# A change to a kernel

A Trainium2 kernel in Tile for eight cores. Each change is traced through the code before it is run; then its result is given, and at the end why.

## The reference

~~~python
import numpy as np
import jax
import jax.numpy as jnp
def _softmax(x, axis=-1):
    return jax.nn.softmax(x, axis=axis)
def _gelu(x):
    return jax.nn.gelu(x, approximate=True)
def _silu(x):
    return jax.nn.silu(x)
def _sigmoid(x):
    return jax.nn.sigmoid(x)
def _layernorm(x, axis=-1, eps=1e-05):
    m = jnp.mean(x, axis=axis, keepdims=True)
    v = jnp.var(x, axis=axis, keepdims=True)
    return (x - m) / jnp.sqrt(v + eps)
def _scatter_add(tgt, idx, src, axis=0):
    return tgt.at[idx].add(src)
def _segment_sum(src, seg, n):
    return jax.ops.segment_sum(src, seg, n)
kernel_name = 'mk_prb_d1_jaxref_r8_49c55d'
def setup_float32(seed: int=0):
    np.random.seed(seed)
    _w = jnp.asarray
    def _L0_attn_setup():
        import jax, jax.numpy as jnp
        import numpy as np
        D_MODEL = 256
        HEADS = 16
        HEAD_DIM = D_MODEL // HEADS
        key = jax.random.key(0)
        k1, k2, k3 = jax.random.split(key, 3)
        B, S = (1, 256)
        x = jax.random.normal(k1, (B, S, D_MODEL), dtype=jnp.float32)
        Wqkv_w = jax.random.normal(k2, (D_MODEL + 2 * HEAD_DIM, D_MODEL), dtype=jnp.float32) * D_MODEL ** (-0.5)
        Wqkv_b = jnp.zeros((D_MODEL + 2 * HEAD_DIM,), dtype=jnp.float32)
        out_w = jax.random.normal(k3, (D_MODEL, D_MODEL), dtype=jnp.float32) * D_MODEL ** (-0.5)
        out_b = jnp.zeros((D_MODEL,), dtype=jnp.float32)
        return {'x': x, 'Wqkv_w': Wqkv_w, 'Wqkv_b': Wqkv_b, 'out_w': out_w, 'out_b': out_b}
    _L0_attn_in = _L0_attn_setup()
    def _L0_ffn_setup():
        import jax, jax.numpy as jnp
        import numpy as np
        D_MODEL = 256
        FFN_HIDDEN = 256
        N_EXPERTS = 16
        TOP_K = 4
        key = jax.random.key(0)
        k1, k2, k3, k4, k5 = jax.random.split(key, 5)
        scale = 1.0 / np.sqrt(D_MODEL)
        x = jax.random.normal(k1, (2, 512, D_MODEL), dtype=jnp.float32)
        w_router = jax.random.normal(k2, (N_EXPERTS, D_MODEL), dtype=jnp.float32) * scale
        w_gate = jax.random.normal(k3, (N_EXPERTS, D_MODEL, FFN_HIDDEN), dtype=jnp.float32) * scale
        w_up = jax.random.normal(k4, (N_EXPERTS, D_MODEL, FFN_HIDDEN), dtype=jnp.float32) * scale
        w_down = jax.random.normal(k5, (N_EXPERTS, FFN_HIDDEN, D_MODEL), dtype=jnp.float32) * (1.0 / np.sqrt(FFN_HIDDEN))
        return {'x': x, 'w_router': w_router, 'w_gate': w_gate, 'w_up': w_up, 'w_down': w_down}
    _L0_ffn_in = _L0_ffn_setup()
    _d = {'L0_attn_x': _L0_attn_in['x'], 'L0_attn_Wqkv_w': _L0_attn_in['Wqkv_w'], 'L0_attn_Wqkv_b': _L0_attn_in['Wqkv_b'], 'L0_attn_out_w': _L0_attn_in['out_w'], 'L0_attn_out_b': _L0_attn_in['out_b'], 'L0_ffn_w_router': _L0_ffn_in['w_router'], 'L0_ffn_w_gate': _L0_ffn_in['w_gate'], 'L0_ffn_w_up': _L0_ffn_in['w_up'], 'L0_ffn_w_down': _L0_ffn_in['w_down']}
    _x0 = _d['L0_attn_x']
    _d['L0_attn_x'] = jax.random.normal(jax.random.fold_in(jax.random.key(0), 1), (8, 256, 256), dtype=_x0.dtype)
    del _x0
    return _d
def reference_float32(L0_attn_x, L0_attn_Wqkv_w, L0_attn_Wqkv_b, L0_attn_out_w, L0_attn_out_b, L0_ffn_w_router, L0_ffn_w_gate, L0_ffn_w_up, L0_ffn_w_down):
    def _L0_attn_ref(x, Wqkv_w, Wqkv_b, out_w, out_b):
        import jax, jax.numpy as jnp
        import numpy as np
        D_MODEL = 256
        HEADS = 16
        HEAD_DIM = D_MODEL // HEADS
        B, S, _ = x.shape
        qkv = jnp.einsum('bsd,ed->bse', x, Wqkv_w) + Wqkv_b
        q = qkv[..., :D_MODEL]
        k = qkv[..., D_MODEL:D_MODEL + HEAD_DIM]
        v = qkv[..., D_MODEL + HEAD_DIM:]
        q = q.reshape(B, S, HEADS, HEAD_DIM)
        scale = 1.0 / np.sqrt(HEAD_DIM)
        scores = jnp.einsum('bqhd,bkd->bhqk', q, k) * scale
        min_val = jnp.finfo(scores.dtype).min
        causal = jnp.tril(jnp.ones((S, S), dtype=bool))
        scores = jnp.where(causal[None, None], scores, min_val)
        attn = jax.nn.softmax(scores, axis=-1)
        ctx = jnp.einsum('bhqk,bkd->bqhd', attn, v)
        ctx = ctx.reshape(B, S, D_MODEL)
        out = jnp.einsum('bsd,ed->bse', ctx, out_w) + out_b
        return out
    def _L0_ffn_ref(x, w_router, w_gate, w_up, w_down):
        import jax, jax.numpy as jnp
        import numpy as np
        D_MODEL = 256
        FFN_HIDDEN = 256
        N_EXPERTS = 16
        TOP_K = 4
        B, S, D = x.shape
        xt = x.reshape(-1, D)
        logits = jnp.einsum('td,ed->te', xt, w_router)
        probs = jax.nn.softmax(logits, axis=-1)
        top_w, top_e = jax.lax.top_k(probs, TOP_K)
        top_w = top_w / jnp.sum(jnp.abs(top_w), axis=-1, keepdims=True)
        out = jnp.zeros_like(xt)
        for e in range(N_EXPERTS):
            coeff = jnp.sum(jnp.where(top_e == e, top_w, 0.0), axis=-1)
            h = jax.nn.silu(xt @ w_gate[e]) * (xt @ w_up[e])
            out = out + coeff[:, None] * (h @ w_down[e])
        return out.reshape(B, S, D)
    x = L0_attn_x
    xn = _layernorm(x, axis=-1)
    x = x + _L0_attn_ref(xn, L0_attn_Wqkv_w, L0_attn_Wqkv_b, L0_attn_out_w, L0_attn_out_b) + _L0_ffn_ref(xn, L0_ffn_w_router, L0_ffn_w_gate, L0_ffn_w_up, L0_ffn_w_down)
    return x
_drawn_inputs = setup_float32
def setup_float32(seed=0):
    import zlib
    import numpy as np
    out = dict(_drawn_inputs(seed))
    spreads = {'L0_attn_Wqkv_b': (0.0, 0.1), 'L0_attn_out_b': (0.0, 0.1)}
    factors = {}
    for name, (base, spread) in spreads.items():
        noise = np.random.default_rng([zlib.crc32(name.encode()), seed]).standard_normal(out[name].shape)
        drawn = base * np.exp(spread * noise) if base else spread * noise
        out[name] = jnp.asarray(drawn.astype(out[name].dtype))
    for name, factor in factors.items():
        out[name] = (out[name] * factor).astype(out[name].dtype)
    return out
def setup_inputs():
    return {k: jnp.asarray(v).astype(jnp.bfloat16) for k, v in setup_float32(0).items()}
def reference(**inputs):
    out = reference_float32(**{k: v.astype(jnp.float32) for k, v in inputs.items()})
    return jax.tree.map(lambda v: v.astype(jnp.bfloat16), out)
~~~

## The kernel

This version passes the check below.

~~~python
from concourse import mybir
import concourse.bass as bass
from concourse.masks import make_identity
from concourse.replica_groups import get_cc_xor_peer_info
ACT = mybir.ActivationFunctionType
OP = mybir.AluOpType
ET = mybir.EngineType
BF = mybir.dt.bfloat16
F32 = mybir.dt.float32
U32 = mybir.dt.uint32
ALL8 = ("core_a", "core_b", "hbm")
NE = 16
N_TANH = 6
N_SPLIT = 5
AHEAD = {7: (10, 11), 8: (12, 13), 9: (14,), 10: (15,)}
NEAR, FAR = range(1, 4), range(4, 8)
ARRIVALS = ((0, range(1, 8)), (1, NEAR), (1, FAR))
def input_shard_spec():
    return {"L0_attn_x": (ALL8, None, None)}
def route_to_rank0(arm, rank):
    first = arm.logical - arm.logical % 8
    return get_cc_xor_peer_info(first + rank, rank, node_id_4=arm.node_id_4)
def arrivals_at_rank0(arm, ranks):
    return sum(route_to_rank0(arm, r).peer_dma_mask.bit_count() for r in ranks)
def kernel(tc, ins, outs):
    nc = tc.nc
    out = outs[0]
    x = ins["L0_attn_x"]
    wqkv, bqkv = ins["L0_attn_Wqkv_w"], ins["L0_attn_Wqkv_b"]
    wo, bo = ins["L0_attn_out_w"], ins["L0_attn_out_b"]
    wr = ins["L0_ffn_w_router"]
    wg, wu, wd = ins["L0_ffn_w_gate"], ins["L0_ffn_w_up"], ins["L0_ffn_w_down"]
    with (
        tc.tile_pool(name="const", bufs=1) as cp,
        tc.tile_pool(name="work", bufs=3) as wp,
        tc.tile_pool(name="safe", bufs=1) as sp,
        tc.tile_pool(name="ps", bufs=6, space=bass.MemoryType.PSUM) as ps,
        tc.tile_pool(name="psacc", bufs=1, space=bass.MemoryType.PSUM) as pacc,
    ):
        def bank(shape, dt=F32):
            return ps.tile(shape, dt, name="bank", tag="bank")
        x_sb = cp.tile([128, 2, 256], BF, name="x_sb")
        nc.sync.dma_start(out=x_sb[:], in_=x[0].rearrange("(n p) d -> p n d", p=128))
        wq_sb = cp.tile([128, 2, 256], BF, name="wq_sb")
        nc.sync.dma_start(out=wq_sb[:], in_=wqkv[0:256, :].rearrange("(n p) d -> p n d", p=128))
        wkv_sb = cp.tile([32, 256], BF, name="wkv_sb")
        wr_sb = cp.tile([16, 256], BF, name="wr_sb")
        b_row = cp.tile([1, 288], BF, name="b_row")
        W = {}
        wo_sb = cp.tile([128, 2, 256], BF, name="wo_sb")
        groups = [(0, 1), (1, 2), (2, 4), (4, 6), (6, 8), (8, 10), (10, 12), (12, 14), (14, 16)]
        for a, b in groups:
            for nm, src in (("g", wg), ("u", wu), ("d", wd)):
                t = cp.tile([128, b - a, 2, 256], BF, name=f"w{nm}{a}")
                nc.sync.dma_start(out=t[:], in_=src[a:b].rearrange("e (k p) h -> p e k h", p=128))
                for e in range(a, b):
                    W[nm, e] = t[:, e - a]
                if (nm, a) == ("g", 0):
                    nc.sync.dma_start(out=wkv_sb[:], in_=wqkv[256:288, :])
            if a == 2:
                nc.sync.dma_start(out=wo_sb[:], in_=wo[:, :].rearrange("(n p) d -> p n d", p=128))
        warm = cp.tile([128, 256], BF, name="warm")
        nc.vector.memset(warm[:], 0.0)
        ident = cp.tile([128, 128], BF, name="ident")
        bo_rows = cp.tile([128, 256], BF, name="bo_rows")
        with tc.manual_schedule(engines={ET.Pool, ET.Activation}):
            make_identity(nc, ident[:])
            nc.gpsimd.dma_start(out=wr_sb[:], in_=wr[:, :])
            nc.gpsimd.dma_start(out=b_row[:], in_=bqkv[:].rearrange("(o e) -> o e", o=1))
            nc.gpsimd.dma_start(out=bo_rows[:], in_=bo[:].rearrange("(o e) -> o e", o=1).broadcast_to([128, 256]))
            nc.scalar.preload_act_table_set("sqrt_and_others")
        ones = cp.tile([128, 128], BF, name="ones")
        nc.vector.memset(ones[:], 1.0)
        k_row = cp.tile([1, 8, 16], BF, name="k_row")
        halves = cp.tile([1, 2, 4, 32], BF, name="halves")
        nc.vector.memset(halves[:], 0.0)
        for b in range(2):
            nc.vector.memset(halves[:, b, :, 16 * b : 16 * b + 16], 1.0)
        wqT = cp.tile([128, 2, 256], BF, name="wqT")
        wkT = cp.tile([128, 2, 8, 16], BF, name="wkT")
        lg = cp.tile([128, 2, 20], F32, name="lg")
        nc.vector.memset(lg[:], 3.0e38)
        c = cp.tile([128, 2, 4, 32], BF, name="c")
        nc.gpsimd.memset(c[:], 0.0)
        V = cp.tile([128, 2, 17], BF, name="V")
        nc.gpsimd.memset(V[:, :, 16:17], 1.0)
        st = cp.tile([128, 2, 6], F32, name="st")
        mv = cp.tile([128, 2, 2], F32, name="mv")
        std = cp.tile([128, 2], F32, name="std")
        rstd = cp.tile([128, 2], F32, name="rstd")
        eps = cp.tile([128, 1], F32, name="eps")
        nc.gpsimd.memset(eps[:], 1e-5)
        xb = cp.tile([128, 2, 256], F32, name="xb")
        xn = cp.tile([128, 2, 256], BF, name="xn")
        xT = cp.tile([128, 2, 256], BF, name="xT")
        xnT = cp.tile([128, 2, 256], BF, name="xnT")
        wrT = cp.tile([128, 2, 16], BF, name="wrT")
        wvT = cp.tile([128, 2, 16], BF, name="wvT")
        bcol = cp.tile([128, 5], F32, name="bcol")
        k1col = cp.tile([128, 1], F32, name="k1col")
        w1 = cp.tile([128, 16], F32, name="w1")
        m8 = cp.tile([128, 2, 8], F32, name="m8")
        rep = cp.tile([128, 2, 20], F32, name="rep")
        nb = cp.tile([128, 2], F32, name="nb")
        ex = cp.tile([128, 2, 16], F32, name="ex")
        mk = cp.tile([128, 2, 16], F32, name="mk")
        em = cp.tile([128, 2, 16], F32, name="em")
        sm = cp.tile([128, 2], F32, name="sm")
        rs = cp.tile([128, 2], F32, name="rs")
        cT = cp.tile([128, 256], BF, name="cT")
        qT = cp.tile([128, 2, 256], BF, name="qT")
        kT = cp.tile([128, 2, 256], BF, name="kT")
        P0 = cp.tile([128, 16, 256], BF, name="P0")
        P1 = cp.tile([128, 16, 128], BF, name="P1")
        ctx = cp.tile([128, 2, 256], BF, name="ctx")
        Z = cp.tile([128, 2, 16], F32, name="Z")
        flag = cp.tile([1, 1], F32, name="flag")
        woT = cp.tile([128, 2, 256], BF, name="woT")
        ctxT = cp.tile([128, 2, 256], BF, name="ctxT")
        acc = [pacc.tile([128, 256], F32, name=f"acc{n}") for n in range(2)]
        ct_ps = acc[0][:].bitcast(BF)[:, 0:256]
        G, H, S, CB, XC = {}, {}, {}, {}, {}
        def transposes(src, ks=(0, 1)):
            t = bank([128, 2, 256], BF)
            for k in ks:
                for n in range(2):
                    nc.tensor.transpose(t[:, k, n * 128 : (n + 1) * 128], src[:, n, k * 128 : (k + 1) * 128], ident[:])
            return t
        def keep_warm(count, n=64):
            for _ in range(count):
                nc.tensor.matmul(acc[0][:, 0:n], lhsT=warm[:, 0:128], rhs=warm[:, 0:n], start=True, stop=True)
        def layer_norm():
            for n in range(2):
                nc.vector.bn_stats(out=st[:, n], in_=x_sb[:, n])
            for n in range(2):
                nc.vector.bn_aggr(out=mv[:, n], in_=st[:, n])
            nc.scalar.activation(std[:], mv[:, :, 1], ACT.Sqrt, bias=eps[:])
            nc.vector.tensor_copy(xT[:], xT_ps[:])
            nc.vector.reciprocal(rstd[:], std[:])
            for n in range(2):
                nc.vector.tensor_scalar(
                    out=xn[:, n], in0=x_sb[:, n], scalar1=mv[:, n, 0:1], scalar2=rstd[:, n : n + 1],
                    op0=OP.subtract, op1=OP.mult,
                )
        def transpose_xn(n):
            b = bank([128, 2, 128], BF)
            for k in range(2):
                nc.tensor.transpose(b[:, k], xn[:, n, k * 128 : (k + 1) * 128], ident[:])
            (nc.vector.tensor_copy if n else nc.scalar.copy)(xnT[:, :, n * 128 : n * 128 + 128], b[:])
        def q_weights(m):
            tp = bank([128, 2, 128], BF)
            for k in range(2):
                nc.tensor.transpose(tp[:, k], wq_sb[:, m, k * 128 : (k + 1) * 128], ident[:])
            return lambda: nc.vector.tensor_copy(wqT[:, :, 128 * m : 128 * m + 128], tp[:])
        def kv_weights():
            tp = bank([128, 2, 32], BF)
            for k in range(2):
                nc.tensor.transpose(tp[:, k], wkv_sb[:, k * 128 : (k + 1) * 128], ident[0:32, 0:32])
            def copies():
                nc.scalar.copy(wkT[:], tp[:, :, 0:16].unsqueeze(2).broadcast_to([128, 2, 8, 16]))
                nc.scalar.copy(wvT[:], tp[:, :, 16:32])
            return copies
        def bias_columns():
            bps = bank([128, 5])
            rows = [b_row[:, 0:128], b_row[:, 128:256], k_row[:].rearrange("p i r -> p (i r)")]
            rows += [halves[:, b].rearrange("p i r -> p (i r)") for b in range(2)]
            for j, row in enumerate(rows):
                nc.tensor.matmul(bps[:, j : j + 1], lhsT=row, rhs=ones[0:1, 0:1], start=True, stop=True)
            nc.vector.tensor_copy(bcol[:], bps[:])
            nc.vector.tensor_tensor(out=k1col[:], in0=bcol[:, 2:3], in1=bcol[:, 4:5], op=OP.mult)
        def router_weights():
            tp = bank([128, 2, 16], BF)
            for k in range(2):
                nc.tensor.transpose(tp[:, k], wr_sb[:, k * 128 : (k + 1) * 128], ident[0:16, 0:16])
            return lambda: nc.vector.tensor_copy(wrT[:], tp[:])
        def logits():
            l_ps = bank([128, 3, 16])
            for n in range(2):
                for k in range(2):
                    nc.tensor.matmul(l_ps[:, n], lhsT=xT[:, k, n * 128 : (n + 1) * 128], rhs=wrT[:, k], start=k == 0, stop=k == 1)
            for k in range(2):
                nc.tensor.matmul(l_ps[:, 2], lhsT=ones[:], rhs=wrT[:, k], start=k == 0, stop=k == 1)
            return l_ps
        def router_logits(l_ps):
            for n in range(2):
                nc.vector.scalar_tensor_tensor(out=lg[:, n, 0:16], in0=w1[:], scalar=mv[:, n, 0:1], in1=l_ps[:, n], op0=OP.mult, op1=OP.add)
        def top4():
            nc.vector.scalar_tensor_tensor(out=nb[:], in0=m8[:, :, 4], scalar=-1.0, in1=rstd[:], op0=OP.mult, op1=OP.mult)
            for n in range(2):
                nc.scalar.activation(ex[:, n], lg[:, n, 0:16], ACT.Exp, bias=nb[:, n : n + 1], scale=rstd[:, n : n + 1])
        def top4_mask():
            for n in range(2):
                nc.vector.match_replace(out=rep[:, n], in_to_replace=m8[:, n], in_values=lg[:, n], imm_value=-3.0e38)
            nc.vector.tensor_tensor(out=mk[:], in0=rep[:, :, 0:16], in1=lg[:, :, 0:16], op=OP.not_equal)
        def weights_of_experts():
            for n in range(2):
                nc.vector.scalar_tensor_tensor(out=em[:, n], in0=ex[:, n], scalar=1.0, in1=mk[:, n], op0=OP.mult, op1=OP.mult, accum_out=sm[:, n : n + 1])
            nc.vector.reciprocal(rs[:], sm[:])
            for n in range(2):
                nc.vector.tensor_scalar(
                    out=c[:, n, :, 0:16], in0=em[:, n].unsqueeze(1).broadcast_to([128, 4, 16]), scalar1=rs[:, n : n + 1], scalar2=None, op0=OP.mult
                )
        def transpose_c():
            for n in range(2):
                nc.tensor.transpose(ct_ps[:, n * 128 : n * 128 + 128], c[:, n].rearrange("p g e -> p (g e)"), ident[:])
        def coeff_rows():
            nc.vector.tensor_copy(cT[:], ct_ps)
        def coeff(e):
            cb = wp.tile([128, 256], BF, name="cb", bufs=8)
            nc.vector.stream_shuffle(out=cb[:].bitcast(U32), in_=cT[:].bitcast(U32), mask=[e] * 32)
            CB[e] = cb
        def scaled_x(e):
            if e not in CB:
                coeff(e)
            xc = wp.tile([128, 2, 256], BF, name="xc", bufs=8)
            nc.gpsimd.tensor_tensor(out=xc[:], in0=xnT[:], in1=CB[e][:].unsqueeze(1).broadcast_to([128, 2, 256]), op=OP.mult)
            XC[e] = xc
        def gate_up(e, between=None):
            g, u = bank([128, 2, 256]), bank([128, 2, 256])
            for dst, nm, src in ((g, "g", xnT), (u, "u", XC.get(e, xnT))):
                for m in range(2):
                    for k in range(2):
                        nc.tensor.matmul(dst[:, m], lhsT=W[nm, e][:, k, m * 128 : m * 128 + 128], rhs=src[:, k], start=k == 0, stop=k == 1)
                if between and nm == "g":
                    between()
            G[e] = (g, u)
        def glu(e, post=None):
            g, u = G[e]
            s = wp.tile([128, 2, 256], BF, name="s")
            h = wp.tile([128, 2, 256], BF, name="h", bufs=5)
            if e < N_TANH:
                a = wp.tile([128, 2, 256], BF, name="a")
                nc.scalar.activation(s[:], g[:], ACT.Tanh, scale=0.5)
                nc.vector.scalar_tensor_tensor(out=a[:], in0=s[:], scalar=1.0, in1=g[:], op0=OP.add, op1=OP.mult)
                if post:
                    post()
                nc.vector.scalar_tensor_tensor(out=h[:], in0=u[:], scalar=0.5, in1=a[:], op0=OP.mult, op1=OP.mult)
            else:
                nc.scalar.activation(s[:], g[:], ACT.Silu)
                nc.vector.tensor_tensor(out=h[:], in0=s[:], in1=u[:], op=OP.mult)
            H[e] = h
        def scale_h(e):
            hc = wp.tile([128, 2, 256], BF, name="hc")
            nc.vector.tensor_tensor(out=hc[:], in0=H[e][:], in1=CB[e][:].unsqueeze(1).broadcast_to([128, 2, 256]), op=OP.mult)
            H[e] = hc
        def down(e):
            for n in range(2):
                for k in range(2):
                    nc.tensor.matmul(acc[n][:], lhsT=H[e][:, k, n * 128 : n * 128 + 128], rhs=W["d", e][:, k], start=e == 0 and k == 0, stop=False)
        def gate_up_half(e, n):
            t = slice(n * 128, n * 128 + 128)
            gu = bank([128, 2, 2, 128])
            gu = [gu[:, 0], gu[:, 1]] if (e, n) != (NE - 1, 1) else [bank([128, 2, 128])[:] for _ in range(2)]
            for q, (nm, src) in enumerate((("g", xnT), ("u", XC[e]))):
                for m in range(2):
                    for k in range(2):
                        nc.tensor.matmul(gu[q][:, m], lhsT=W[nm, e][:, k, m * 128 : m * 128 + 128], rhs=src[:, k, t], start=k == 0, stop=k == 1)
            s = wp.tile([128, 2, 128], BF, name="s2", bufs=4)
            h = wp.tile([128, 2, 128], BF, name="h2", bufs=6)
            nc.scalar.activation(s[:], gu[0], ACT.Silu)
            nc.vector.tensor_tensor(out=h[:], in0=s[:], in1=gu[1], op=OP.mult)
            H[e, n] = h
        def down_half(e, n):
            for k in range(2):
                nc.tensor.matmul(acc[n][:], lhsT=H[e, n][:, k], rhs=W["d", e][:, k], start=False, stop=e == NE - 1 and k == 1)
        def key_proj():
            k_ps = bank([128, 256])
            for k in range(2):
                nc.tensor.matmul(k_ps[:], lhsT=wkT[:, k].rearrange("p i r -> p (i r)"), rhs=xnT[:, k], start=k == 0, stop=k == 1)
            return k_ps
        def value_proj():
            v_ps = bank([128, 2, 16])
            for n in range(2):
                for k in range(2):
                    nc.tensor.matmul(v_ps[:, n], lhsT=xnT[:, k, n * 128 : (n + 1) * 128], rhs=wvT[:, k], start=k == 0, stop=False)
                nc.tensor.matmul(v_ps[:, n], lhsT=ones[0:1, :], rhs=b_row[:, 272:288], start=False, stop=True)
            nc.scalar.copy(V[:, :, 0:16], v_ps[:])
        def keys():
            nc.vector.tensor_scalar(out=kT[:, 0], in0=k_ps[:], scalar1=bcol[:, 2:3], scalar2=bcol[:, 3:4], op0=OP.add, op1=OP.mult)
            nc.scalar.activation(kT[:, 1], k_ps[:], ACT.Identity, bias=k1col[:], scale=bcol[:, 4:5])
        def q_proj(m):
            for k in range(2):
                nc.tensor.matmul(acc[m][:], lhsT=wqT[:, k, 128 * m : 128 * m + 128], rhs=xnT[:, k], start=k == 0, stop=k == 1)
        def queries(m):
            nc.scalar.activation(qT[:, m], acc[m][:], ACT.Identity, bias=bcol[:, m : m + 1])
        def scores(rnd, half):
            sps = [bank([128, 512]) for _ in range(2)]
            blocks = [(m, b) for m in ((rnd,) if rnd < 2 else (0, 1)) for b in range(2)]
            keys, queries = (slice(0, 128), slice(0, 256)) if rnd < 2 else (slice(128, 256), slice(128, 256))
            w = 512 // len(blocks)
            for c0, (m, b) in enumerate(blocks):
                for i in range(2):
                    r = slice(64 * half + 32 * i, 64 * half + 32 * i + 32)
                    nc.tensor.matmul(sps[i][:, c0 * w : c0 * w + w], lhsT=kT[r, b, keys], rhs=qT[r, m, queries], start=True, stop=True)
            S[rnd, half] = sps
        def exps(rnd, half):
            if rnd < 2:
                o = P0[:, 8 * rnd + 4 * half : 8 * rnd + 4 * half + 4]
                d = o[:, :, 0:128]
                for i in range(2):
                    nc.scalar.activation(o[:, 2 * i : 2 * i + 2], S[rnd, half][i][:].rearrange("p (b q) -> p b q", b=2), ACT.Exp, scale=0.25)
                nc.gpsimd.affine_select(out=d, in_=d, pattern=[[0, 4], [1, 128]], compare_op=OP.is_ge, fill=0.0, base=0, channel_multiplier=-1)
            else:
                o = P1[:, 8 * half : 8 * half + 8]
                for i in range(2):
                    nc.scalar.activation(o[:, 4 * i : 4 * i + 4], S[rnd, half][i][:].rearrange("p (j q) -> p j q", j=4), ACT.Exp, scale=0.25)
                nc.gpsimd.affine_select(out=o, in_=o, pattern=[[0, 8], [1, 128]], compare_op=OP.is_ge, fill=0.0, base=0, channel_multiplier=-1)
        def check_sums():
            bad = wp.tile([128, 2], BF, name="bad")
            junk = wp.tile([128, 2, 16], F32, name="junk")
            for i, (lim, op) in enumerate(((1e-20, OP.max), (1e20, OP.min))):
                nc.vector.scalar_tensor_tensor(out=junk[:], in0=Z[:], scalar=lim, in1=Z[:], op0=op, op1=OP.not_equal, accum_out=bad[:, i : i + 1])
            return bad
        def raise_flag(bad):
            f_ps = bank([1, 1])
            for i in range(2):
                nc.tensor.matmul(f_ps[:], lhsT=ones[:, 0:1], rhs=bad[:, i : i + 1], start=i == 0, stop=i == 1)
            nc.vector.tensor_copy(flag[:], f_ps[:])
        def safe_attention():
            b, cx, pt = bank([128, 256]), bank([128, 4, 16]), bank([128, 4, 2, 128], BF)
            for n in range(2):
                w = 128 * (n + 1)
                for j in range(4):
                    sm_in = sp.tile([128, 4, 256], F32, name="sm_in")
                    for i in range(4):
                        m, g = j // 2, 2 * (j % 2) + i // 2
                        r = slice(32 * g, 32 * g + 32)
                        nc.tensor.matmul(b[:, 0:w], lhsT=qT[r, m, n * 128 : n * 128 + 128], rhs=kT[r, i % 2, 0:w], start=True, stop=True)
                        nc.vector.tensor_copy(sm_in[:, i, 0:w], b[:, 0:w])
                    d = sm_in[:, :, w - 128 : w]
                    nc.gpsimd.affine_select(out=d, in_=d, pattern=[[0, 4], [-1, 128]], compare_op=OP.is_ge, fill=-3.0e38, base=0, channel_multiplier=1)
                    mx = sp.tile([128, 4], F32, name="mx")
                    nc.vector.reduce_max(mx[:], sm_in[:, :, 0:w], axis=mybir.AxisListType.X)
                    nc.vector.tensor_tensor(out=sm_in[:, :, 0:w], in0=sm_in[:, :, 0:w], in1=mx[:].unsqueeze(2).broadcast_to([128, 4, w]), op=OP.subtract)
                    P = sp.tile([128, 4, 256], BF, name="P")
                    nc.scalar.activation(P[:, :, 0:w], sm_in[:, :, 0:w], ACT.Exp, scale=0.25)
                    z = sp.tile([128, 4], F32, name="z")
                    nc.vector.reduce_sum(z[:], P[:, :, 0:w], axis=mybir.AxisListType.X)
                    for i in range(4):
                        for k in range(n + 1):
                            nc.tensor.transpose(pt[:, i, k], P[:, i, k * 128 : k * 128 + 128], ident[:])
                    PT = sp.tile([128, 4, 2, 128], BF, name="PT")
                    nc.vector.tensor_copy(PT[:, :, 0 : n + 1], pt[:, :, 0 : n + 1])
                    for i in range(4):
                        for k in range(n + 1):
                            nc.tensor.matmul(cx[:, i], lhsT=PT[:, i, k], rhs=V[:, k, 0:16], start=k == 0, stop=k == n)
                    nc.vector.reciprocal(z[:], z[:])
                    nc.vector.tensor_tensor(
                        out=ctx[:, n, 64 * j : 64 * j + 64].rearrange("p (i r) -> p i r", i=4), in0=cx[:],
                        in1=z[:].unsqueeze(2).broadcast_to([128, 4, 16]), op=OP.mult,
                    )
        def attend(n):
            cx = bank([128, 16, 17])
            for h in range(16):
                nc.tensor.matmul(cx[:, h], lhsT=P0[:, h, n * 128 : n * 128 + 128], rhs=V[:, 0], start=True, stop=n == 0)
                if n == 1:
                    nc.tensor.matmul(cx[:, h], lhsT=P1[:, h % 8 // 2 * 4 + h // 8 * 2 + h % 2], rhs=V[:, 1], start=False, stop=True)
            return cx
        def row_sums(n, cx):
            nc.vector.tensor_copy(Z[:, n], cx[:, :, 16])
        def normalise_rows(n, cx):
            rz = wp.tile([128, 16], F32, name="rz")
            nc.vector.reciprocal(rz[:], Z[:, n])
            nc.vector.tensor_tensor(
                out=ctx[:, n].rearrange("p (h r) -> p h r", h=16), in0=cx[:, :, 0:16],
                in1=rz[:].unsqueeze(2).broadcast_to([128, 16, 16]), op=OP.mult,
            )
        def out_weights():
            t = transposes(wo_sb)
            nc.scalar.copy(woT[:], t[:])
        def context():
            t = transposes(ctx)
            nc.scalar.copy(ctxT[:], t[:])
        def out_proj():
            for n in range(2):
                for k in range(2):
                    nc.tensor.matmul(acc[n][:], lhsT=ctxT[:, k, n * 128 : n * 128 + 128], rhs=woT[:, k], start=False, stop=False)
        mine = [cp.tile([128, 256], BF, name=f"mine{n}") for n in range(2)]
        every = [cp.tile([128, 7, 256], BF, name=f"every{n}") for n in range(2)]
        with tc.manual_schedule(engines={ET.PE, ET.Activation, ET.DVE, ET.Pool}):
            nc.gpsimd.memset(every[0][:], 0.0)
            nc.gpsimd.tensor_copy(k_row[:], b_row[:, 256:272].unsqueeze(1).broadcast_to([1, 8, 16]))
            nc.gpsimd.memset(every[1][:], 0.0)
            nc.gpsimd.tensor_tensor(out=xb[:], in0=x_sb[:], in1=bo_rows[:].unsqueeze(1).broadcast_to([128, 2, 256]), op=OP.add)
            keep_warm(36)
            xT_ps = transposes(x_sb)
            layer_norm()
            nc.scalar.preload_act_table_set("exp_and_others")
            keep_warm(4)
            copies = [q_weights(m) for m in range(2)]
            keep_warm(10)
            copy_kv_weights = kv_weights()
            copies.append(router_weights())
            for f in copies:
                f()
            keep_warm(4)
            transpose_xn(0)
            transpose_xn(1)
            copy_kv_weights()
            l_ps = logits()
            nc.vector.tensor_scalar(out=w1[:], in0=l_ps[:, 2], scalar1=-1.0, scalar2=None, op0=OP.mult)
            bias_columns()
            router_logits(l_ps)
            for n in range(2):
                nc.vector.max(out=m8[:, n], in_=lg[:, n])
            q_proj(0)
            queries(0)
            k_ps = key_proj()
            top4()
            keys()
            top4_mask()
            q_proj(1)
            value_proj()
            gate_up(0)
            weights_of_experts()
            gate_up(1)
            scores(0, 0)
            transpose_c()
            def first_rows():
                coeff_rows()
                coeff(3)
                scaled_x(3)
            glu(0, first_rows)
            glu(1)
            exps(0, 0)
            queries(1)
            scores(0, 1)
            exps(0, 1)
            gate_up(2)
            glu(2, lambda: coeff(4))
            scaled_x(4)
            scores(1, 0)
            exps(1, 0)
            coeff(0)
            scale_h(0)
            gate_up(3)
            glu(3, lambda: coeff(5))
            scaled_x(5)
            scores(1, 1)
            exps(1, 1)
            coeff(1)
            scale_h(1)
            scores(2, 0)
            exps(2, 0)
            down(0)
            gate_up(4)
            coeff(2)
            scale_h(2)
            coeff(6)
            glu(4)
            scores(2, 1)
            exps(2, 1)
            down(1)
            down(2)
            gate_up(5)
            cx0 = attend(0)
            coeff(7)
            scaled_x(6)
            row_sums(0, cx0)
            normalise_rows(0, cx0)
            cx1 = attend(1)
            scaled_x(7)
            down(3)
            down(4)
            sums = []
            def last_sums():
                row_sums(1, cx1)
                sums.append(check_sums())
                gate_up(6, lambda: raise_flag(sums[0]))
            glu(5, last_sums)
            out_weights()
            nc.scalar.preload_act_table_set("silu_and_others")
            normalise_rows(1, cx1)
            coeff(8)
            scaled_x(8)
            reg = nc.values_load(flag[:].bitcast(mybir.dt.int32))
            with tc.If(reg != 0, preferred_fallthrough_block=False):
                nc.scalar.preload_act_table_set("exp_and_others")
                safe_attention()
                nc.scalar.preload_act_table_set("silu_and_others")
            glu(6)
            scaled_x(9)
            down(5)
            context()
            for e in range(7, NE - N_SPLIT):
                gate_up(e)
                glu(e)
                down(e - 1)
                if e == 7:
                    out_proj()
                for f in AHEAD[e]:
                    scaled_x(f)
            lag = [lambda: down(NE - N_SPLIT - 1)]
            for n in range(2):
                for e in range(NE - N_SPLIT, NE):
                    gate_up_half(e, n)
                    if len(lag) == 2 and (n == 0 or e < NE - 2):
                        lag.pop(0)()
                    lag.append(lambda e=e, n=n: down_half(e, n))
                    if n == 1 and e == NE - N_SPLIT:
                        for f in lag[:-1]:
                            f()
                        del lag[:-1]
                        nc.vector.tensor_tensor(out=mine[0][:], in0=acc[0][:], in1=xb[:, 0], op=OP.add)
            for f in lag:
                f()
            nc.vector.tensor_tensor(out=mine[1][:], in0=acc[1][:], in1=xb[:, 1], op=OP.add)
        with tc.collective(replica_groups=[list(range(8))], shared_outs=[t[:] for t in every], sems=len(ARRIVALS)) as cc:
            for arm in tc.SwitchCoreId([ET.Pool, ET.SP, ET.Activation]):
                rank = arm.logical % 8
                if rank:
                    peer = route_to_rank0(arm, rank)
                    for sem, (n, ranks) in zip(cc.sems, ARRIVALS):
                        if rank in ranks:
                            cc.remote_dma(
                                every[n][:, rank - 1], mine[n][:], remote_sem=sem,
                                pid=peer.peer_pid, routing_id=peer.peer_routing_id, dma_engine_mask=peer.peer_dma_mask,
                            )
                    continue
                cc.wait_entry_barrier(synchronizes=[])
                for n in range(2):
                    nc.scalar.dma_start(out=out[0, n * 128 : n * 128 + 128, :], in_=mine[n][:])
                for sem, (n, ranks) in zip(cc.sems, ARRIVALS):
                    first, last = ranks[0], ranks[-1]
                    cc.wait_inc(sem, arrivals_at_rank0(arm, ranks), acquire=[every[n][:, first - 1 : last]])
                    nc.sync.dma_start(
                        out=out[first : last + 1, n * 128 : n * 128 + 128, :].rearrange("r p d -> p r d"), in_=every[n][:, first - 1 : last]
                    )
~~~

## The check

Each version is built for the chip and then run in the instruction-level simulator with its race detector on. The run must end, and the outputs must be finite and agree with the reference within bounds. A version can fail by a data race, a semaphore race, a deadlock, NaN or inf, wrong values, a read of memory that it has not written, or a refusal by the build. The simulator fills memory that was never written with NaN and refuses most reads of bytes that still belong to an earlier tile. Tile gives a tile its slot at its first write; tiles of one tag take their slots in the order in which the code first writes them, while other ready work may be reordered; a deadlock over slots is found when the kernel is built.

## Change 1, to the kernel above

~~~diff
--- before.py
+++ after.py
@@ -97,7 +97,6 @@
         wrT = cp.tile([128, 2, 16], BF, name="wrT")
         wvT = cp.tile([128, 2, 16], BF, name="wvT")
         bcol = cp.tile([128, 5], F32, name="bcol")
-        k1col = cp.tile([128, 1], F32, name="k1col")
         w1 = cp.tile([128, 16], F32, name="w1")
         m8 = cp.tile([128, 2, 8], F32, name="m8")
         rep = cp.tile([128, 2, 20], F32, name="rep")
@@ -109,6 +108,7 @@
         rs = cp.tile([128, 2], F32, name="rs")
         cT = cp.tile([128, 256], BF, name="cT")
         qT = cp.tile([128, 2, 256], BF, name="qT")
+        k_sb = cp.tile([128, 256], BF, name="k_sb")
         kT = cp.tile([128, 2, 256], BF, name="kT")
         P0 = cp.tile([128, 16, 256], BF, name="P0")
         P1 = cp.tile([128, 16, 128], BF, name="P1")
@@ -119,6 +119,7 @@
         ctxT = cp.tile([128, 2, 256], BF, name="ctxT")
         acc = [pacc.tile([128, 256], F32, name=f"acc{n}") for n in range(2)]
         ct_ps = acc[0][:].bitcast(BF)[:, 0:256]
+        v_ps = acc[1][:, 0:32].rearrange("p (n r) -> p n r", n=2)
         G, H, S, CB, XC = {}, {}, {}, {}, {}
         def transposes(src, ks=(0, 1)):
             t = bank([128, 2, 256], BF)
@@ -167,7 +168,6 @@
             for j, row in enumerate(rows):
                 nc.tensor.matmul(bps[:, j : j + 1], lhsT=row, rhs=ones[0:1, 0:1], start=True, stop=True)
             nc.vector.tensor_copy(bcol[:], bps[:])
-            nc.vector.tensor_tensor(out=k1col[:], in0=bcol[:, 2:3], in1=bcol[:, 4:5], op=OP.mult)
         def router_weights():
             tp = bank([128, 2, 16], BF)
             for k in range(2):
@@ -196,6 +196,7 @@
             for n in range(2):
                 nc.vector.scalar_tensor_tensor(out=em[:, n], in0=ex[:, n], scalar=1.0, in1=mk[:, n], op0=OP.mult, op1=OP.mult, accum_out=sm[:, n : n + 1])
             nc.vector.reciprocal(rs[:], sm[:])
+        def spread_weights():
             for n in range(2):
                 nc.vector.tensor_scalar(
                     out=c[:, n, :, 0:16], in0=em[:, n].unsqueeze(1).broadcast_to([128, 4, 16]), scalar1=rs[:, n : n + 1], scalar2=None, op0=OP.mult
@@ -267,17 +268,17 @@
             k_ps = bank([128, 256])
             for k in range(2):
                 nc.tensor.matmul(k_ps[:], lhsT=wkT[:, k].rearrange("p i r -> p (i r)"), rhs=xnT[:, k], start=k == 0, stop=k == 1)
-            return k_ps
+            nc.scalar.activation(k_sb[:], k_ps[:], ACT.Identity, bias=bcol[:, 2:3])
         def value_proj():
-            v_ps = bank([128, 2, 16])
             for n in range(2):
                 for k in range(2):
                     nc.tensor.matmul(v_ps[:, n], lhsT=xnT[:, k, n * 128 : (n + 1) * 128], rhs=wvT[:, k], start=k == 0, stop=False)
                 nc.tensor.matmul(v_ps[:, n], lhsT=ones[0:1, :], rhs=b_row[:, 272:288], start=False, stop=True)
-            nc.scalar.copy(V[:, :, 0:16], v_ps[:])
+        def copy_values():
+            nc.scalar.copy(V[:, :, 0:16], v_ps)
         def keys():
-            nc.vector.tensor_scalar(out=kT[:, 0], in0=k_ps[:], scalar1=bcol[:, 2:3], scalar2=bcol[:, 3:4], op0=OP.add, op1=OP.mult)
-            nc.scalar.activation(kT[:, 1], k_ps[:], ACT.Identity, bias=k1col[:], scale=bcol[:, 4:5])
+            for b in range(2):
+                nc.vector.tensor_scalar(out=kT[:, b], in0=k_sb[:], scalar1=bcol[:, 3 + b : 4 + b], scalar2=None, op0=OP.mult)
         def q_proj(m):
             for k in range(2):
                 nc.tensor.matmul(acc[m][:], lhsT=wqT[:, k, 128 * m : 128 * m + 128], rhs=xnT[:, k], start=k == 0, stop=k == 1)
@@ -403,31 +404,31 @@
             router_logits(l_ps)
             for n in range(2):
                 nc.vector.max(out=m8[:, n], in_=lg[:, n])
+            key_proj()
             q_proj(0)
             queries(0)
-            k_ps = key_proj()
             top4()
             keys()
             top4_mask()
             q_proj(1)
-            value_proj()
             gate_up(0)
             weights_of_experts()
+            scores(0, 0)
             gate_up(1)
-            scores(0, 0)
             transpose_c()
+            glu(0, spread_weights)
+            exps(0, 0)
             def first_rows():
                 coeff_rows()
                 coeff(3)
                 scaled_x(3)
-            glu(0, first_rows)
-            glu(1)
-            exps(0, 0)
+            glu(1, first_rows)
             queries(1)
             scores(0, 1)
             exps(0, 1)
-            gate_up(2)
+            gate_up(2, value_proj)
             glu(2, lambda: coeff(4))
+            copy_values()
             scaled_x(4)
             scores(1, 0)
             exps(1, 0)
@@ -451,6 +452,7 @@
             scores(2, 1)
             exps(2, 1)
             down(1)
+            out_weights()
             down(2)
             gate_up(5)
             cx0 = attend(0)
@@ -468,7 +470,6 @@
                 sums.append(check_sums())
                 gate_up(6, lambda: raise_flag(sums[0]))
             glu(5, last_sums)
-            out_weights()
             nc.scalar.preload_act_table_set("silu_and_others")
             normalise_rows(1, cx1)
             coeff(8)
~~~

### Trace

1. The diff, hunk by hunk.
   - `k1col` goes; `k_sb` [128, 256] BF arrives in SBUF.
   - `v_ps` becomes columns 0:32 of `acc[1]`, viewed as [128, 2, 16].
   - `bias_columns` loses the `k1col` product.
   - `weights_of_experts` is split. The write of `c[:, n, :, 0:16]` moves into `spread_weights`.
   - `key_proj` evacuates through ACT into `k_sb`; `value_proj` takes no bank; `copy_values` is new; `keys` makes both halves on DVE from `k_sb`.
   - Main order: `key_proj()` before `q_proj(0)`, `scores(0, 0)` before `gate_up(1)`, `glu(0, spread_weights)` after `transpose_c()`, `first_rows` under `glu(1)`, `value_proj` inside `gate_up(2)`, `copy_values()` after `glu(2)`, `out_weights()` between `down(1)` and `down(2)`.

2. `k_sb`. Writer: `nc.scalar.activation(k_sb[:], k_ps[:], ACT.Identity, bias=bcol[:, 2:3])`. `bcol` is written in `bias_columns()`, which is called earlier. Readers: `keys()`, called after `key_proj()`. The two products use `bcol[:, 3:4]` and `bcol[:, 4:5]`, the masks for b = 0 and 1. Algebra: (k + bias) * mask, the same as before up to one bf16 rounding. A [128, 1] F32 scalar on a DVE SBUF-to-SBUF op is legal. No remaining line names `k1col`.

3. `v_ps` in `acc[1]`. Does it overwrite live queries? `q_proj(1)` writes `acc[1]`, and `queries(1)` reads it, traced before `gate_up(2, value_proj)`. The overwrite therefore waits on that ACT read. `copy_values()` reads the values before `down(0)` writes `acc[1]` with `start=True` at e = 0, k = 0. Within the bank, group n = 0 has finished when group n = 1 clears the written-bits; the Trainium skill's PSUM page says only bits are cleared, not data, so columns 0:16 stay valid. `V` is first read by `attend(0)`, after the copy. Closed by the position of `queries(1)`.

4. Slots of tag `bank`, six of them, in first-write order: l_ps, bps, k_ps, g0, u0, s00a, s00b, g1, u1, s01a, s01b, g2, u2, s10a, s10b.
   - g1 takes over from l_ps (six places earlier is bps; either one has its DVE readers queued before), and u1 from k_ps at the latest, which ACT evacuates into `k_sb` early.
   - s01a and s01b want g0 and u0, released by `glu(0)`. Its DVE part includes `spread_weights`, whose write of `c` waits for the reads by `transpose_c` on PE. Those stand ahead of `scores(0, 1)` in the PE queue, so no cycle forms.
   - g2 and u2 want s00a and s00b, released by `exps(0, 0)`, queued on ACT after the tanh of `glu(0)` only.
   - s10a and s10b want g1 and u1, released by `glu(1)`. Its `first_rows` needs only the transposes, which are already done.

5. `out_weights()` after `down(1)`. Preceding banks are s20a, s20b, g4, u4, s21a, s21b. The new tile takes s20a, read by `exps(2, 0)`, already queued on ACT. Next g5 takes s20b, u5 takes g4, cx0 takes u4, cx1 takes s21a, g6 takes s21b, and f_ps takes the `out_weights` tile, whose ACT copy stands before the tanh of `glu(5)`. `glu(4)` precedes all of this. `wo_sb` is loaded early on the sync queue, and `woT` is first read in `out_proj`. No wait points backwards.

6. `c`. Who writes it before the first read? Lines in traced order:
   - `nc.gpsimd.memset(c[:], 0.0)`
   - `weights_of_experts()`, now ending at `nc.vector.reciprocal(rs[:], sm[:])`, with no write of `c`
   - `scores(0, 0)`, `gate_up(1)`
   - `transpose_c()`, which reads `c[:, n]` for n = 0 and 1 into `ct_ps`
   - `glu(0, spread_weights)`, which writes `c[:, n, :, 0:16]`.

   Could the scheduling carry the write ahead of the read? PE and DVE are in `tc.manual_schedule`, and dependencies come from access history in trace order. The transposes are traced before the write, so the edge between them is write-after-read: DVE waits for PE. The only write the transposes depend on is the memset. They read zeros on every schedule. Nothing is unwritten, and nothing is unordered.

7. Is `c` transposed again after the spread? `transpose_c` has one call. `first_rows` under `glu(1)` runs `coeff_rows()`, which copies `ct_ps` to `cT`; `cT` is all 0. No later line writes `cT`.

8. Following the zeros:
   - e = 0, 1, 2: `coeff(e)` shuffles 0 into `CB[e]`, and `scale_h(e)` makes `H[e]` = 0.
   - e = 3: `scaled_x(3)` gives `xc` = 0, so u = 0 in `gate_up(3)`, and h = (u * 0.5) * a = 0.
   - Middle trip e = 8: u = 0, h = silu(g) * 0 = 0.
   - Last, e = 15, in `gate_up_half`: `XC[15]` = 0, h = 0.

   Every `down` adds 0 to `acc`. The output becomes x + attention + bias, with the whole expert term missing.

9. Size of the loss. Gate and up activations have spread near 1 and top-4 weights are normalised to sum 1, so the missing term is a few tenths per element against an output of order 1. That is far above bf16 rounding. All values stay finite: 0 times a finite number, and `Z` is untouched by `c`, so the fallback flag does not change.

10. Weighing. Steps 2 to 5 show ordered accesses, legal operands and no slot cycle. Step 6 is certain on every schedule: the transposes take the zeroed `c` before `spread_weights` fills it. The run should end cleanly, with finite outputs that lack the expert sum, so the comparison with the reference is expected to fail.

Verdict before the run: it gives wrong values (chance of passing: 2 in 100).

### Result

The version gave wrong values.

~~~text
AssertionError: relative error 2.941982e-01 > 2e-2
assert 0.2941982175146933 < 0.02
~~~

## Trying a fix

Step 6 found this fault. The relative error of 2.941982e-01 against 2e-2 is the expert term lost when `transpose_c()` reads the zeroed `c`. The repair must place the transposes after `spread_weights` and before `coeff_rows()`, keeping the split.

~~~diff
--- before.py
+++ after.py
@@ -416,6 +416,6 @@
             scores(0, 0)
             gate_up(1)
+            glu(0, spread_weights)
             transpose_c()
-            glu(0, spread_weights)
             exps(0, 0)
             def first_rows():
~~~

The transposes now wait for the DVE writes of `c`, and `first_rows` under `glu(1)` still follows them. The new risk is a cycle: PE waits for `spread_weights`, which stands behind the gate product of expert 0. That product needs only the tanh and g0, both fed by earlier PE work, and `transpose_c` takes no bank. A second fault hidden by the zeros, such as in `v_ps` or the extra key rounding, looks unlikely. Chance of passing: 93 in 100.

The patched version passed the check.

The pass confirms that filling `c` before `transpose_c()` restores the expert term, and that the new order builds without a slot deadlock; the patched version was not run on a chip. The patch cures the fault and keeps the split. It gives up the transposes' freedom to run before the gate product of expert 0, and PE work behind them waits too. Calling `transpose_c()` at the head of `first_rows` is another possible place (not run).

## Why change 1 failed

In straight-line Tile code, outside loops and `tile_critical`, a read of a tile sees only the writes traced before it, and the ordering that Tile generates keeps a wrong program order intact; the rule comes from Tile's dependency tracking over the traced code. Before the change, `weights_of_experts` itself wrote `c[:, n, :, 0:16]`, ahead of `transpose_c()`. A chip would execute the same ordered zeros and be just as wrong (not run).

The trace in hindsight. The forecast was right, and by the real cause. Steps 6, 7 and 8 decided it, and step 9's estimate of a few tenths fits the reported error.

Step 4 leaves one count open: it says "g1 takes over from l_ps", and its own parenthesis has bps six places earlier. Taken in turn over six slots, the order l_ps, bps, k_ps, g0, u0, s00a, s00b, g1 gives l_ps's slot to s00b and bps's slot to g1, but slots come from a free pool, and DVE reads bps before it last reads l_ps, so the turn need not hold. Counted in turn, its other pairs and those of step 5 recount correctly.

The first result settles that the build found no slot deadlock and that no race or unwritten read stopped the run, so the ordering and slot doubts of steps 2 to 5 closed as forecast. A failed comparison does not show that the keys and values of steps 2 and 3 are right. The patched version keeps those lines and passes, which shows that the output made with them agrees with the reference within the bound.

To carry over. When a write is split out of a helper and deferred into a callback, check that the callback runs in program order before the first reader. A buffer zeroed beforehand turns a late write into silent zeros, with no unwritten read or race to report.
